# A change to a kernel

A Trainium2 kernel in Tile. Each change is traced through the code before it is run; then its result is given, and at the end why.

## The inputs

From the reference program:

~~~python
kernel_name = 'mk_adaln_ffn_d2_seqx_r8_82e8f0'
~~~

The reference program's inputs, by name, type and shape:

~~~text
x: float32 [8, 128, 512]
itok_B_0_7: int32 [8]
itok_B_3_7: int32 [8]
L0_cond_W: float32 [512, 512]
L0_cond_Wr: float32 [8, 512]
L0_cond_A: float32 [8, 16, 512]
L0_cond_B: float32 [8, 512, 16]
L0_ffn_qweight_gu: uint32 [64, 2752]
L0_ffn_qzeros_gu: uint32 [4, 344]
L0_ffn_scales_gu: float32 [4, 2752]
L0_ffn_g_idx_gu: int32 [512]
L0_ffn_qweight_down: uint32 [172, 512]
L0_ffn_qzeros_down: uint32 [10, 64]
L0_ffn_scales_down: float32 [10, 512]
L0_ffn_g_idx_down: int32 [1376]
L1_cond_weight: float32 [8, 512, 512]
L1_ffn_ln_w: float32 [512]
L1_ffn_gate_w: float32 [1792, 512]
L1_ffn_up_w: float32 [1792, 512]
L1_ffn_down_w: float32 [512, 1792]
~~~

## The kernel

This version passes the check below. Parts that the changes do not touch are left out, as marked.

~~~python
from contextlib import ExitStack
import numpy as np
import concourse.bacc as bacc
import concourse.bass as bass
import concourse.tile as tile
from concourse import mybir
from concourse._compat import with_exitstack
from concourse.bass_utils import run_bass_kernel_spmd
from concourse.engine_type import EngineType
from concourse.masks import make_identity
F32 = mybir.dt.float32
F32R = mybir.dt.float32r
I32 = mybir.dt.int32
U32 = mybir.dt.uint32
U16 = mybir.dt.uint16
BF16 = mybir.dt.bfloat16
AF = mybir.ActivationFunctionType
ALU = mybir.AluOpType
P = 128
B, T, D = 8, 128, 512
NT = B * T
TB = 512
NTB = NT // TB
NWARM = 13
KC = D // P
E, R = 8, 16
LANG_BIAS = 5.0
SCALING = 2.0
RMS_EPS = 1e-5
INTER0 = 1376
NW = INTER0 // 8
NJ0 = 11
CH0 = [P] * 10 + [INTER0 - 10 * P]
NG_GU = 4
NG_D = 10
BLOCKS0 = [(0, 4), (4, 8), (8, 11)]
INTER1 = 1792
NJ1 = INTER1 // P
BLOCKS1 = [(0, 4), (4, 8), (8, 11), (11, 14)]
EPS = 2.0**-12
HSCALE = 1.0 - 2.0**-13
FAR = 2.0**12
LEAST, MOST = 2.0**-60, 2.0**60
NGOOD = KC + NJ0 + 3 * (2 * NJ0 + KC)
def network(tc: tile.TileContext, a, out, by_groups, flag=None):
    with ExitStack() as ctx:
        network_in(ctx, tc, a, out, by_groups, flag)
def network_in(ctx, tc, a, out, by_groups, flag):
    nc = tc.nc
    const = ctx.enter_context(tc.tile_pool(name="const", bufs=1, side="left"))
    psum = ctx.enter_context(tc.tile_pool(name="psum", bufs=4, space=bass.MemoryType.PSUM))
    def pair(name):
        return psum.tile([P, 2, 512], F32, tag="ps", name=name)
    def bank(name):
        return pair(name)[:, 0, :]
    def banks_of(name, n):
        some = [pair(name) for _ in range(n // 2)]
        return [x[:, i, :] for x in some for i in range(2)]
    xT = const.tile([P, KC, NT], F32, name="xT")
    a3 = [const.tile([P, KC, NT], F32R, name=f"a{i}") for i in range(2)]
    cond_stack, h_stack, w1_stack, ad_stack = (ExitStack() for _ in range(4))
    cp = cond_stack.enter_context(tc.tile_pool(name="cond", bufs=1, side="right"))
    def split(x, hld, scaled=False, low_on=None):
        hi, lo, di = hld
        nc.scalar.activation(hi, x, AF.Copy, scale=HSCALE)
        low = x if scaled else lo
        (low_on or nc.vector).tensor_tensor(low, x, hi.bitcast(F32), ALU.subtract)
        if scaled:
            nc.scalar.activation(lo, x, AF.Copy, scale=1.0 / EPS)
        else:
            low = lo.bitcast(F32)
        nc.vector.scalar_tensor_tensor(di, low, -1.0 / EPS, hi.bitcast(F32), ALU.mult, ALU.add)
    def products(banks, pairs):
        b0, b1 = banks
        n = len(pairs)
        for i, (w, r) in enumerate(pairs):
            nc.tensor.matmul(b1, lhsT=w[2], rhs=r[2], start=(i == 0), stop=(i == n - 1))
        for h in range(2):
            for i, (w, r) in enumerate(pairs):
                nc.tensor.matmul(
                    b0, lhsT=w[h], rhs=r[h], start=(h == 0 and i == 0), stop=(h == 1 and i == n - 1)
                )
    def behind(inst, other):
        info = mybir.DependencyInfo(mybir.DependencyClass.NoSync, mybir.DependencyReason.SCHED_ONLY)
        tc.add_manual_dep(inst.ins, other.ins.name, info, reason="order")
    def joined(out, banks, tmp, add=None):
        nc.scalar.activation(tmp, banks[1], AF.Copy, scale=-EPS)
        if add is not None:
            nc.gpsimd.tensor_tensor(tmp, tmp, add, ALU.add)
        nc.vector.scalar_tensor_tensor(out, banks[0], 1.0 + EPS, tmp, ALU.mult, ALU.add)
    xsrc = a["xT"].rearrange("(c p) t -> p c t", p=P)
    wa = cp.tile([P, KC, E + E * R], F32, name="wa")
    wT = cp.tile([P, KC, D], F32, name="wT")
    bT = cp.tile([P, D], F32, name="bT")
    g_idx = const.tile([P, KC + NJ0], I32, name="g_idx")
    ids = const.tile([P, 2, B], I32, name="ids")
    shifts = const.tile([P, 2], U16, name="shifts")
    def load_x(c, tb):
        cols = slice(tb * TB, (tb + 1) * TB)
        (nc.sync, nc.scalar)[c % 2].dma_start(out=xT[:, c, cols], in_=xsrc[:, c, cols])
    nc.sync.dma_start(out=wa, in_=a["WA"])
    for c in (1, 0, 3, 2):
        load_x(c, 0)
    for half, eng in enumerate((nc.sync, nc.scalar)):
        cs = slice(2 * half, 2 * half + 2)
        eng.dma_start(out=wT[:, cs, :], in_=a["WT"][:, cs, :])
# ... lines 107 to 114 left out
    ones = cp.tile([P, TB], BF16, name="ones")
    nc.vector.memset(ones, 1.0)
    idle = bank("idle")
    for _ in range(NWARM):
        nc.tensor.matmul(idle, lhsT=ones[:, :P], rhs=ones, start=True, stop=True)
    iota_p = const.tile([P, 1], I32, name="iota_p")
    nc.gpsimd.iota(iota_p, pattern=[[0, 1]], base=0, channel_multiplier=1)
    iota_e = const.tile([P, E], I32, name="iota_e")
    nc.gpsimd.iota(iota_e, pattern=[[1, E]], base=0, channel_multiplier=0)
    ident = const.tile([P, P], F32, name="ident")
    make_identity(nc, ident)
    eps = const.tile([P, 1], F32, name="eps")
    nc.gpsimd.memset(eps, RMS_EPS)
    ln_w = const.tile([P, KC], F32, name="ln_w")
    def in_range(dst, src, n, name):
        wrap = const.tile(list(src.shape), F32, name=f"wrap_{name}")
        nc.vector.tensor_scalar(wrap, src, 0.0, float(n), ALU.is_lt, ALU.mult)
        nc.vector.tensor_tensor(wrap, wrap, src, ALU.add)
        nc.vector.tensor_scalar(dst, wrap, 0.0, float(n - 1), ALU.max, ALU.min)
    idx = const.tile([P, KC + NJ0], I32, name="idx")
    row1 = const.tile([P, B], I32, name="row1")
    def indices():
        in_range(idx[:, :KC], g_idx[:, :KC], NG_GU, "gu")
        in_range(idx[:, KC:], g_idx[:, KC:], NG_D, "d")
        lora = const.tile([P, B], F32, name="lora")
        in_range(lora, ids[:, 1, :], E, "l1")
        nc.vector.scalar_tensor_tensor(
            row1, lora, float(P), iota_p.to_broadcast([P, B]), ALU.mult, ALU.add
        )
    def gather(dst, table, at):
        return nc.gpsimd.indirect_dma_start(
            out=dst,
            out_offset=None,
            in_=table,
            in_offset=bass.IndirectOffsetOnAxis(ap=at, axis=0),
        )
# ... lines 151 to 153 left out
        for i, ps in enumerate(banks_of("experts", TB // T // 2)):
# ... lines 155 to 167 left out
    def gated(tb, banks):
        nb = TB // T
        ct = lambda shape, name, dt=F32: cp.tile(shape, dt, tag=name, bufs=2, name=name)
# ... lines 171 to 173 left out
        for i, ps in enumerate(banks):
# ... lines 175 to 197 left out
        for i, ps in enumerate(banks):
# ... lines 199 to 206 left out
    def base_of(tb):
        got = banks_of("base", KC)
        for m in range(KC):
            for c in range(KC):
                nc.tensor.matmul(
                    got[m],
                    lhsT=wT[:, c, m * P : (m + 1) * P],
                    rhs=xT[:, c, tb * TB : (tb + 1) * TB],
                    start=(c == 0),
                    stop=False,
                )
        return got
    def low_rank(base, hg):
        pg = bank("hgT")
        for i in range(TB // T):
            nc.tensor.transpose(pg[:, i * T : (i + 1) * T], hg[:, i, :], ident)
        hgT = cp.tile([P, TB], F32, tag="hgT", bufs=2, name="hgT_sb")
        nc.scalar.copy(hgT, pg)
        for m in range(KC):
            nc.tensor.matmul(
                base[m], lhsT=bT[:, m * P : (m + 1) * P], rhs=hgT, start=False, stop=True
            )
    def nibble(dst, src, s):
        nc.vector.tensor_scalar(dst, src, 4 * s, 15, ALU.logical_shift_right, ALU.bitwise_and)
    def own_nibble(dst, src, k):
        nc.vector.tensor_scalar(
            dst, src, shifts[: dst.shape[0], k // 10 : k // 10 + 1], 15,
            ALU.logical_shift_right, ALU.bitwise_and,
        )
    def zeros_gu(zq, qz, s, j0, j1):
        w = CH0[j0] // 8
        dst = zq.rearrange("p a j (s i) -> p a j s i", s=8)[:, :, :, s, :]
        src = qz[:, s // 4, :, 16 * j0 : 16 * j0 + (j1 - j0) * w]
        nibble(dst, src.rearrange("p a (j i) -> p a j i", i=w), s % 4)
    def zeros_d(zq, qz, r):
        nibble(zq[:, :, r * P : (r + 1) * P], qz, r)
    def differences(dst, wq, zq):
        nc.vector.scalar_tensor_tensor(dst, wq, 1.0, zq, ALU.subtract, ALU.subtract)
    def quantised(dst, wq, zq, n):
        differences(
            dst.rearrange("p c (h n) -> p (c h) n", n=n), wq.rearrange("p c (h n) -> p (c h) n", n=n), zq
        )
    def by_groups_of_scales():
        gu_stack = ExitStack()
        gup = gu_stack.enter_context(tc.tile_pool(name="gup", bufs=1, side="left"))
        sc = const.tile([P, 2 * NJ0, NG_GU], F32, name="sc")
        scd = const.tile([P, KC, NG_D], F32, name="scd")
        qz = gup.tile([P, 2, 2 * KC, NW], U16, name="qz")
        qws, qwds, wqs, dqs, zqs, wds, h2 = {}, {}, {}, {}, {}, {}, {}
        queues = {"act": [], "dve": []}
        load = {"act": 0.0, "dve": 0.0}
        clock = [0.0]
        def load_qw(j0, j1):
            n0, n1 = 2 * P * j0, 2 * P * j0 + 2 * sum(CH0[j0:j1])
            t = gup.tile([P, KC, 4 * P], U16, tag="qw", bufs=2, name="qw")
            nc.sync.dma_start(out=t[:, :, : n1 - n0], in_=a["qw_gu"][:, :, n0:n1])
            for j in range(j0, j1):
                at = 2 * P * (j - j0)
                qws[j] = t[:, :, at : at + 2 * CH0[j]]
        pairs0 = [(j, min(j + 2, NJ0)) for j in range(0, NJ0, 2)]
        load_qw(*pairs0[0])
        nc.sync.dma_start(
            out=qz.rearrange("p h a w -> p (h a w)"), in_=a["qzb_gu"].partition_broadcast(P)
        )
        load_qw(*pairs0[1])
        nc.sync.dma_start(out=sc, in_=a["sc_gu_T"])
        nc.sync.dma_start(out=scd, in_=a["sc_d_T"])
        nc.sync.dma_start(out=ln_w, in_=a["ln_w"])
        qzd = gup.tile([P, NJ0, P], U16, name="qzd")
        nc.sync.dma_start(
            out=qzd.rearrange("p k n -> p (k n)"), in_=a["qzb_d"].partition_broadcast(P)
        )
        def charge(engine, us):
            load[engine] = max(load[engine], clock[0] - 0.3) + us
        def queue(engine, name, us, fn, first=False, at=0.0):
            q = queues[engine]
            q.insert(0 if first else len(q), (name, us, at, fn))
        def run(engine, i):
            name, us, _, fn = queues[engine].pop(i)
            charge(engine, us)
            fn()
        def pump(slack=0.4):
            for engine, q in queues.items():
                while load[engine] < clock[0] + slack:
                    now = max(load[engine], clock[0])
                    ready = [i for i, task in enumerate(q) if task[2] <= now]
                    if not ready:
                        break
                    run(engine, ready[0])
        def flush(name):
            for engine in ("act", "dve", "act", "dve"):
                while any(task[0] == name for task in queues[engine]):
                    run(engine, 0)
        def queue_zeros(j0, j1, name):
            w = CH0[j0]
            zq = gup.tile([P, 2 * KC, j1 - j0, w], U16, tag="zq", bufs=2, name="zq")
            for j in range(j0, j1):
                zqs[j] = zq[:, :, j - j0, :]
            for s in range(8):
                queue("dve", name, 0.1 + 0.06 * (j1 - j0), lambda s=s: zeros_gu(zq, qz, s, j0, j1))
        def queue_weights(j, name):
            n = CH0[j]
            wq = gup.tile([P, KC, 2 * n], U16, tag="wq", bufs=2, name="wq")
            dq = gup.tile([P, KC, 2 * n], F32R, tag="dq", bufs=4, name="dq")
# ... lines 311 to 319 left out
        def load_down(k0, k1):
            qwds[k0] = gup.tile([P, k1 - k0, D], U16, tag="qwd", bufs=2, name="qwd")
            nc.sync.dma_start(out=qwds[k0], in_=a["qw_d"][:, k0:k1, :])
        def queue_down(k0, k1, name):
            nk = k1 - k0
            wq = gup.tile([P, nk, D], U16, tag="wqd", bufs=1, name="wqd")
            zq = gup.tile([P, nk, D], U16, tag="zqd", bufs=1, name="zqd")
# ... lines 327 to 334 left out
            for k in range(k0, k1):
                wds[k] = hp.tile([P, D], F32R, tag="wd", bufs=4, name="wd")
# ... lines 337 to 341 left out
        ratio = const.tile([P, 2 * NJ0, NG_GU - 1], F32, name="ratio")
        ratio_d = const.tile([P, KC, NG_D - 1], F32, name="ratio_d")
        def ratios():
            for r, s in ((ratio, sc), (ratio_d, scd)):
                nc.vector.tensor_tensor(r, s[:, :, 1:], s[:, :, 1:], ALU.mult)
                nc.vector.tensor_scalar(r, r, LEAST**2, None, ALU.is_lt)
                nc.vector.tensor_tensor(r, r, s[:, :, 1:], ALU.add)
                nc.vector.reciprocal(r, r)
                nc.vector.tensor_tensor(r, r, s[:, :, :-1], ALU.mult)
        def rescale(ps, by):
            wide = ps.free_size() > 512
            cost = {"act": 1.12 if wide else 0.66, "dve": 1.2 if wide else 0.69}
            engine = min(cost, key=lambda e: max(load[e], clock[0]) + cost[e])
            charge(engine, cost[engine])
            if engine == "act":
                nc.scalar.activation(ps, ps, AF.Copy, scale=by)
            else:
                nc.vector.tensor_scalar(ps, ps, by, None, ALU.mult)
        def spent(n):
            clock[0] += 0.232 * n
        def gu_products(ps, j, half, c, tb):
            for i in range(2):
                nc.tensor.matmul(
                    ps,
                    lhsT=dqs[j][:, c, half, :],
                    rhs=a3[i][:, c, tb * TB : (tb + 1) * TB],
                    start=(c == 0 and i == 0),
                    stop=(i == 1),
                    skip_group_check=(c > 0),
                )
            spent(2)
        def gu_final(ps, j, half, sl, h, width):
            n = CH0[j]
            s = sc[:n, 2 * j + half, NG_GU - 1 :]
            if half == 0:
                charge("act", 0.1 + 0.001 * width)
                last_silu[0] = nc.scalar.activation(sl, ps, AF.Silu, scale=s)
            else:
                charge("dve", 0.15 + 0.00105 * width)
                nc.vector.scalar_tensor_tensor(h, ps, s, sl, ALU.mult, ALU.mult)
        def queue_split(j, h, hi, lo, width):
            us = 0.1 + 0.001 * width
            def low():
                nc.vector.tensor_tensor(lo, h, hi.bitcast(F32), ALU.subtract)
            def high():
                nc.scalar.activation(hi, h, AF.Copy, scale=HSCALE)
                queue("dve", f"h{j}", us, low, first=True, at=load["act"] + 0.3)
            queue("act", f"h{j}", us, high, first=True, at=clock[0] + 0.6)
        def h_tiles(j):
            n = CH0[j]
            sl = gup.tile([P, 2, TB], F32, tag="sl", bufs=2, name="sl")[:n]
            h = gup.tile([P, 2, TB], F32, tag="h", bufs=2, name="h")[:n]
            h2[j] = [hp.tile([P, 2, TB], F32R, tag=f"h{i}", bufs=4, name=f"h{i}")[:n] for i in range(2)]
            return sl, h
        def gate_up_pair(j0, j1):
            sums = {(j, half): pair(("gate", "up")[half])[: CH0[j]] for j in (j0, j1) for half in range(2)}
            tiles = {j: h_tiles(j) for j in (j0, j1)}
            for c in range(KC):
                for (j, half), ps in sums.items():
                    for tb in range(NTB):
                        gu_products(ps[:, tb], j, half, c, tb)
                    if c < KC - 1:
                        rescale(ps, ratio[: CH0[j], 2 * j + half, c : c + 1])
                    else:
                        sl, h = tiles[j]
                        gu_final(ps, j, half, sl, h, 1024)
                        if half == 1:
                            queue_split(j, h, *h2[j], 1024)
                    pump()
        def gate_up_one(j):
            sums = [pair(name)[: CH0[j]] for name in ("gate", "up")]
            sl, h = h_tiles(j)
            for c in range(KC):
                for tb in range(NTB):
                    for half, ps in enumerate(sums):
                        gu_products(ps[:, tb], j, half, c, tb)
                        if c < KC - 1:
                            rescale(ps[:, tb], ratio[: CH0[j], 2 * j + half, c : c + 1])
                        else:
                            gu_final(ps[:, tb], j, half, sl[:, tb], h[:, tb], TB)
                            if half == 1:
                                queue_split(j, h[:, tb], *(x[:, tb] for x in h2[j]), TB)
                        pump()
        def down(k0, k1):
            sums = [pair("down") for _ in range(KC)]
            last = k1 == NJ0
            for k in range(k0, k1):
                n = CH0[k]
                ends = k == k1 - 1
                group = min(k, NG_D - 1)
                def one(m, tb):
                    for i in range(2):
                        nc.tensor.matmul(
                            sums[m][:, tb],
                            lhsT=wds[k][:n, m * P : (m + 1) * P],
                            rhs=h2[k][i][:, tb],
                            start=(k == k0 and i == 0),
                            stop=(i == 1),
                            skip_group_check=(k > k0),
                        )
                    spent(2)
                def final(x, m, ps):
                    charge("dve", 0.15 + 0.00105 * ps.free_size())
                    nc.vector.scalar_tensor_tensor(x, ps, scd[:, m, group : group + 1], x, ALU.mult, ALU.add)
                if last and ends:
                    for tb in range(NTB):
                        for m in range(KC):
                            one(m, tb)
                            final(xT[:, m, tb * TB : (tb + 1) * TB], m, sums[m][:, tb])
                            pump()
                    continue
                for m in range(KC):
                    for tb in range(NTB):
                        one(m, tb)
                    if ends:
                        final(xT[:, m, :].rearrange("p (b t) -> p b t", b=2), m, sums[m])
                    elif min(k + 1, NG_D - 1) > group:
                        rescale(sums[m], ratio_d[:, m, k : k + 1])
                    pump()
        def split_condition(tb, base):
            cols = slice(tb * TB, (tb + 1) * TB)
            for m in range(KC):
                hi, lo = (x[:, m, cols] for x in a3)
                nc.scalar.activation(hi, base[m], AF.Copy, scale=HSCALE)
                nc.vector.tensor_tensor(lo, base[m], hi.bitcast(F32), ALU.subtract)
        def verdict():
            want = const.tile([P, KC + NJ0], I32, name="want")
# ... lines 469 to 471 left out
            good = const.tile([P, NGOOD], F32, name="good")
# ... lines 473 to 475 left out
            for name, op in (("least", ALU.min), ("most", ALU.max)):
                t = ends[name] = const.tile([P, ns], F32, name=name)
# ... lines 478 to 483 left out
            count = const.tile([P, 2], F32, name="count")
# ... lines 485 to 487 left out
        with tc.manual_schedule(engines={EngineType.PE, EngineType.DVE, EngineType.Activation}):
# ... lines 489 to 509 left out
            hp = h_stack.enter_context(tc.tile_pool(name="h0", bufs=1, side="right"))
# ... lines 511 to 543 left out
    def in_float32():
        gp_stack = ExitStack()
        work = pools["work"] = ctx.enter_context(tc.tile_pool(name="work", bufs=3, side="left"))
        gp = gp_stack.enter_context(tc.tile_pool(name="gp", bufs=1, side="left"))
        ax = gp.tile([P, KC, NT], F32, name="ax")
        for tb in range(NTB):
# ... lines 550 to 556 left out
        h0 = h_stack.enter_context(tc.tile_pool(name="h0", bufs=1, side="right")).tile([P, NJ0, NT], F32, name="h0")
        sg = gp.tile([P, KC, 2 * INTER0], F32, name="sg")
        qz = gp.tile([P, 2, 2 * KC, NW], U16, name="qz")
# ... lines 560 to 564 left out
        for j in range(NJ0):
            n = CH0[j]
            cols = slice(2 * P * j, 2 * P * j + 2 * n)
            qw, wq = (gp.tile([P, KC, 2 * n], U16, tag=x, bufs=2, name=x) for x in ("qw", "wq"))
            zq = gp.tile([P, 2 * KC, 1, n], U16, tag="zq", bufs=2, name="zq")
            w = gp.tile([P, KC, 2 * n], F32, tag="w", bufs=2, name="w")
# ... lines 571 to 576 left out
            for tb in range(NTB):
# ... lines 578 to 588 left out
                t = work.tile([P, TB], F32, tag="t0", bufs=2, name="t0")[:n]
# ... lines 590 to 592 left out
        with tc.tile_pool(name="gd", bufs=1, side="left") as gd:
            wd = gd.tile([P, NJ0, D], F32, name="wd")
            qzd = gd.tile([P, NJ0, P], U16, name="qzd")
            qwd = gd.tile([P, NJ0, D], U16, name="qwd")
            nc.sync.dma_start(out=qwd, in_=a["qw_d"])
            for k in range(NJ0):
# ... lines 599 to 602 left out
                wq, zq = (gd.tile([P, 1, D], U16, tag=x, bufs=2, name=x) for x in ("wq", "zq"))
                dq = gd.tile([P, D], F32, tag="dq", bufs=2, name="dq")
# ... lines 605 to 625 left out
        open_l1()
    w3, w1s, wgus, pools = {}, {}, {}, {}
    last_silu = [None]
    def load_w1(b):
        w1s[b] = pools["w1"].tile([P, KC * D], F32, tag="w1", bufs=3, name="w1")
        gather(w1s[b], a["w1"], row1[:, b : b + 1])
    def load_wgu(j):
        wgus[j] = pools["l1"].tile([P, KC, 2 * P], F32, tag="wgu", bufs=2, name="wgu")
        nc.sync.dma_start(out=wgus[j], in_=a["wgu1"][j])
    def prepare(j):
        raw = wgus.pop(j)
        w3[j] = []
        for half in range(2):
            t = [pools["l1"].tile([P, KC, P], F32R, tag=f"w{i}", bufs=4, name=f"w{i}") for i in range(3)]
            split(raw[:, :, half * P : (half + 1) * P], t, low_on=nc.gpsimd)
            w3[j].append(t)
        if j + 2 < NJ1:
            load_wgu(j + 2)
    def first_w1():
        pools["w1"] = w1_stack.enter_context(tc.tile_pool(name="w1", bufs=1, side="right"))
        for b in range(3):
            load_w1(b)
    def open_l1():
        if "work" not in pools:
            pools["work"] = ctx.enter_context(tc.tile_pool(name="work", bufs=3, side="left"))
        pools["l1"] = ctx.enter_context(tc.tile_pool(name="l1", bufs=1, side="left"))
        pools["ad"] = ad_stack.enter_context(tc.tile_pool(name="ad", bufs=1, side="left"))
        a3.append(pools["l1"].tile([P, KC, NT], F32R, name="a2"))
        for j in range(2):
            load_wgu(j)
    if by_groups:
        by_groups_of_scales()
    else:
        in_float32()
    h_stack.close()
    root = const.tile([P, 1], F32, name="root")
    behind(nc.scalar.activation(root, eps, AF.Sqrt), last_silu[0])
    prepare(0)
    prepare(1)
    work, ad = pools["work"], pools["ad"]
    def one_of_two(j, tb, n, half):
        cols = slice(tb * TB, (tb + 1) * TB)
        name = ("gate", "up")[half]
        sums = pair(name)[:n]
        banks = [sums[:, i, :] for i in range(2)]
        w = w3[j][half]
        products(banks, [([x[:, c] for x in w], [x[:, c, cols] for x in a3]) for c in range(KC)])
        t = work.tile([P, TB], F32, tag=f"t{half}", bufs=2, name=f"t{half}")[:n]
        joined(t, banks, t)
        if half == 0:
            last_silu[0] = nc.scalar.activation(t, t, AF.Silu)
        return t
    def gate_up(j, tb, n, out, between=None):
        gate = one_of_two(j, tb, n, 0)
        if between is not None:
            between()
        up = one_of_two(j, tb, n, 1)
        out = up if out is None else out
        nc.vector.tensor_tensor(out, gate, up, ALU.mult)
        return out
    last_root = [None]
    def adapt(b):
        ps = bank("adapt")
        wt = w1s.pop(b)
        for c in range(KC):
            nc.tensor.matmul(
                ps,
                lhsT=xT[:, c, b * T : (b + 1) * T],
                rhs=wt[:, c * D : (c + 1) * D],
                start=(c == 0),
                stop=(c == KC - 1),
            )
        sq = work.tile([P, D], F32, tag="t0", bufs=2, name="sq")
        ss = ad.tile([P, 1], F32, tag="ss", bufs=3, name="ss")
        nc.scalar.activation(sq, ps, AF.Square, accum_out=ss)
        last_root[0] = nc.scalar.activation(ss, ss, AF.Sqrt, bias=eps, scale=1.0 / D)
        nc.vector.reciprocal(ss, ss)
        nx = work.tile([P, D], F32, tag="t1", bufs=2, name="nx")
        nc.vector.tensor_scalar(nx, ps, ss, None, ALU.mult)
        return nx
    def normed(b, nx):
        pt = bank("nxT")
        for c in range(KC):
            nc.tensor.transpose(pt[:, c * T : (c + 1) * T], nx[:, c * P : (c + 1) * P], ident)
        raw = ad.tile([P, KC, T], F32, tag="raw", bufs=2, name="raw")
        nc.vector.tensor_tensor(
            raw,
            pt.rearrange("p (c t) -> p c t", c=KC),
            ln_w[:, :, None].to_broadcast([P, KC, T]),
            ALU.mult,
        )
        split(raw, [x[:, :, b * T : (b + 1) * T] for x in a3], scaled=True)
    prev = None
    for b in range(B):
        nx = adapt(b)
        if b + 3 < B:
            load_w1(b + 3)
        if prev is not None:
            normed(b - 1, prev)
        prev = nx
    behind(nc.scalar.activation(root, root, AF.Silu), last_root[0])
    h00 = gate_up(0, 0, P, None, between=lambda: normed(B - 1, prev))
    ad_stack.close()
    w1_stack.close()
    f1 = ctx.enter_context(tc.tile_pool(name="f1", bufs=1, side="right"))
    fh = ctx.enter_context(tc.tile_pool(name="fh", bufs=1, side="left"))
    d3, h3 = {}, {}
    def prepare_down(j):
        raw = f1.tile([P, D], F32, tag="wd", bufs=2, name="wd1")
        nc.sync.dma_start(out=raw, in_=a["wd1"][:, j, :])
        d3[j] = [f1.tile([P, D], F32R, tag=f"d{i}", bufs=4, name=f"d{i}") for i in range(3)]
        split(raw, d3[j], scaled=True, low_on=nc.gpsimd)
    def gate_up3(j, tb):
        h = h00 if (j, tb) == (0, 0) else gate_up(j, tb, P, None)
        h3[j, tb] = [fh.tile([P, TB], F32R, tag=f"h{i}", bufs=9, name=f"h{i}") for i in range(3)]
        split(h, h3[j, tb])
    def down(tb, j0, j1, last, hold):
        cols = slice(tb * TB, (tb + 1) * TB)
        b1 = banks_of("down1d", KC)
        b0 = banks_of("down1", KC)
        parts = [range(j0, j1 - 1), range(j1 - 1, j1)] if hold else [range(j0, j1)]
        def passes(ps, m, js, which):
            for i, (n, j) in enumerate((n, j) for n in which for j in js):
                nc.tensor.matmul(
                    ps[m],
                    lhsT=d3[j][n][:, m * P : (m + 1) * P],
                    rhs=h3[j, tb][n],
                    start=(i == 0 and js[0] == j0),
                    stop=(i == len(which) * len(js) - 1 and js[-1] == j1 - 1),
                )
        for js in parts:
            for m in range(KC):
                passes(b1, m, js, (2,))
            for m in range(KC):
                passes(b0, m, js, (0, 1))
        for m in range(KC):
            tmp = f1.tile([P, TB], F32, tag="dt", bufs=4, name="dt")
            joined(xT[:, m, cols], (b0[m], b1[m]), tmp, add=xT[:, m, cols])
            if last:
                eng = (nc.scalar, nc.sync)[m % 2]
                eng.dma_start(out=out[m * P : (m + 1) * P, cols], in_=xT[:, m, cols])
    for j0, j1 in BLOCKS1:
        order = [(j, tb) for j in range(j0, j1) for tb in range(NTB)]
        if j0 == 0:
            order[1], order[2] = order[2], order[1]
        for j, tb in order:
            if tb == 0:
                prepare_down(j)
            gate_up3(j, tb)
            if tb == 1 and j + 1 < j1 and j + 2 < NJ1:
                prepare(j + 2)
        for tb in range(NTB):
            down(tb, j0, j1, j1 == NJ1, hold=(tb == 0))
            if tb == 0 and j1 + 1 < NJ1:
                prepare(j1 + 1)
@with_exitstack
def adaln_ffn_kernel(ctx: ExitStack, tc: tile.TileContext, a, out):
    nc = tc.nc
    outer = ctx.enter_context(tc.tile_pool(name="outer", bufs=1, side="left"))
    flag = outer.tile([P, 1], I32, name="flag")
    network(tc, a, out, True, flag)
    again = nc.values_load(flag[:1, :], min_val=0, max_val=1)
    with tc.If(again > 0, preferred_fallthrough_block=False, name="again"):
        network(tc, a, out, False)
def hidden_order(w, axis):
    return by_nibbles(w, axis, [16] * KC)
def by_nibbles(w, axis, words):
    w = np.moveaxis(np.asarray(w), axis, 0)
    parts, at = [], 0
    for n in words:
        part = w[at : at + 8 * n]
        parts.append(part.reshape(n, 8, *w.shape[1:]).swapaxes(0, 1).reshape(part.shape))
        at += 8 * n
    return np.moveaxis(np.concatenate(parts), 0, axis)
def x_order(w, axis):
    w = np.moveaxis(np.asarray(w), axis, 0)
    rest = w.shape[1:]
    w = np.moveaxis(w.reshape(64, 2, 4, *rest), (2, 1), (0, 1)).reshape(D, *rest)
    return np.moveaxis(w, 0, axis)
def x_order_undone(w):
    return np.moveaxis(w.reshape(4, 2, 64, -1), (0, 1), (2, 1)).reshape(D, -1)
def pairs(w):
    w = np.ascontiguousarray(w).astype("<u4").view("<u2")
    return w.reshape(w.shape[0], -1, 2).transpose(0, 2, 1)
def inner_order(w, axis):
    return by_nibbles(w, axis, [n // 8 for n in CH0])
def by_partition(qw, words):
    halves = pairs(qw)
    chunks_, at = [], 0
    for n in words:
        part = np.concatenate([halves[at : at + n, s // 4] for s in range(8)])
        chunks_.append(np.pad(part, ((0, P - len(part)), (0, 0)), mode="edge"))
        at += n
    return np.stack(chunks_, axis=1)
def by_output(s):
    s = np.pad(s, ((0, 0), (0, -s.shape[1] % P)), mode="edge")
    return s.reshape(len(s), -1, P).transpose(2, 1, 0)
def gate_up_order(w):
    n = w.shape[0]
    gate, up = (inner_order(h, 1) for h in (w[:, :INTER0], w[:, INTER0:]))
    cols = []
    for j, width in enumerate(CH0):
        cols += [gate[:, P * j : P * j + width], up[:, P * j : P * j + width]]
    return np.concatenate(cols, axis=1).reshape(n, 2 * INTER0)
def chunks(w):
    return w.reshape(-1, P, w.shape[1]).transpose(1, 0, 2)
# ... lines 832 to 838 left out
    gate, up = (i[k].reshape(NJ1, P, KC, P).transpose(0, 3, 2, 1) for k in ("L1_ffn_gate_w", "L1_ffn_up_w"))
# ... lines 840 to 869 left out
def kernel(**inputs):
# ... lines 871 to 873 left out
    for name, v in laid.items():
        arrays[f"in_{name}"] = v
        aps[name] = nc.dram_tensor(
            f"in_{name}", v.shape, mybir.dt.from_np(v.dtype), kind="ExternalInput"
        ).ap()
    out = nc.dram_tensor("out_0", (D, NT), F32, kind="ExternalOutput").ap()
# ... lines 880 to 885 left out
~~~

## The check

Each version is built for the chip and then run in the instruction-level simulator with its race detector on. The run must end, and the outputs must be finite and agree with the reference within bounds. A version can fail by a data race, a semaphore race, a deadlock, NaN or inf, wrong values, a read of memory that it has not written, or a refusal by the build. The simulator fills memory that was never written with NaN and refuses most reads of bytes that still belong to an earlier tile. Tile gives a tile its slot at its first write; tiles of one tag take their slots in the order in which the code first writes them, while other ready work may be reordered; a deadlock over slots is found when the kernel is built. The race detector takes semaphore waits and drains, with what follows from them, as order. Queue order serves between TensorE's matmuls and transposes, except in the row-tile case below; on another engine it does not order a compute instruction's write after an earlier compute instruction's read, whatever the distance. It also counts as data races, when nothing orders them, two engines on one PSUM bank and 32-partition quadrant, reads included; two matmuls from different row tiles of one tiling mode into one bank and quadrant; and two Pool instructions in which different Q7 cores both read or both write the same 16 partitions, the cores being counted from each operand's start partition. A wait on an engine's compute instruction covers its earlier compute instructions. Most reads of SBUF or PSUM bytes last written under another tensor's name are refused, padding included.

## Change 1, to the kernel above

~~~diff
--- before.py
+++ after.py
@@ -39,6 +39,7 @@
 BLOCKS1 = [(0, 4), (4, 8), (8, 11), (11, 14)]
 EPS = 2.0**-12
 HSCALE = 1.0 - 2.0**-13
+DSCALE = -EPS / (1.0 + EPS)
 FAR = 2.0**12
 LEAST, MOST = 2.0**-60, 2.0**60
 NGOOD = KC + NJ0 + 3 * (2 * NJ0 + KC)
@@ -60,34 +61,60 @@
     a3 = [const.tile([P, KC, NT], F32R, name=f"a{i}") for i in range(2)]
     cond_stack, h_stack, w1_stack, ad_stack = (ExitStack() for _ in range(4))
     cp = cond_stack.enter_context(tc.tile_pool(name="cond", bufs=1, side="right"))
-    def split(x, hld, scaled=False, low_on=None):
-        hi, lo, di = hld
-        nc.scalar.activation(hi, x, AF.Copy, scale=HSCALE)
-        low = x if scaled else lo
-        (low_on or nc.vector).tensor_tensor(low, x, hi.bitcast(F32), ALU.subtract)
-        if scaled:
-            nc.scalar.activation(lo, x, AF.Copy, scale=1.0 / EPS)
-        else:
-            low = lo.bitcast(F32)
-        nc.vector.scalar_tensor_tensor(di, low, -1.0 / EPS, hi.bitcast(F32), ALU.mult, ALU.add)
-    def products(banks, pairs):
-        b0, b1 = banks
-        n = len(pairs)
-        for i, (w, r) in enumerate(pairs):
-            nc.tensor.matmul(b1, lhsT=w[2], rhs=r[2], start=(i == 0), stop=(i == n - 1))
-        for h in range(2):
-            for i, (w, r) in enumerate(pairs):
-                nc.tensor.matmul(
-                    b0, lhsT=w[h], rhs=r[h], start=(h == 0 and i == 0), stop=(h == 1 and i == n - 1)
-                )
     def behind(inst, other):
         info = mybir.DependencyInfo(mybir.DependencyClass.NoSync, mybir.DependencyReason.SCHED_ONLY)
         tc.add_manual_dep(inst.ins, other.ins.name, info, reason="order")
-    def joined(out, banks, tmp, add=None):
-        nc.scalar.activation(tmp, banks[1], AF.Copy, scale=-EPS)
-        if add is not None:
-            nc.gpsimd.tensor_tensor(tmp, tmp, add, ALU.add)
-        nc.vector.scalar_tensor_tensor(out, banks[0], 1.0 + EPS, tmp, ALU.mult, ALU.add)
+    queues = {"act": [], "dve": []}
+    load = {"act": 0.0, "dve": 0.0}
+    clock = [0.0]
+    def charge(engine, us):
+        load[engine] = max(load[engine], clock[0] - 0.3) + us
+    def took(engine, n):
+        return 0.1 + n / 1000 if engine == "act" else 0.15 + n / 950
+    def queue(engine, name, us, fn, first=False, at=0.0):
+        q = queues[engine]
+        q.insert(0 if first else len(q), (name, us, at, fn))
+    def run(engine, i):
+        name, us, _, fn = queues[engine].pop(i)
+        charge(engine, us)
+        fn()
+    def pump(slack=0.4):
+        for engine, q in queues.items():
+            while load[engine] < clock[0] + slack:
+                now = max(load[engine], clock[0])
+                ready = [i for i, task in enumerate(q) if task[2] <= now]
+                if not ready:
+                    break
+                run(engine, ready[0])
+    def flush(name):
+        for engine in ("act", "dve", "act", "dve"):
+            while any(task[0] == name for task in queues[engine]):
+                run(engine, 0)
+    def spent(n):
+        clock[0] += 0.2326 * n
+    def rescale(ps, by):
+        n = ps.free_size()
+        engine = min(load, key=lambda e: max(load[e], clock[0]) + took(e, n))
+        charge(engine, took(engine, n))
+        if engine == "act":
+            nc.scalar.activation(ps, ps, AF.Copy, scale=by)
+        else:
+            nc.vector.tensor_scalar(ps, ps, by, None, ALU.mult)
+    def queue_split(name, x, parts):
+        n = x.free_size()
+        hi, lo = parts[:2]
+        def low():
+            nc.vector.tensor_tensor(lo, x, hi.bitcast(F32), ALU.subtract)
+            if len(parts) == 3:
+                queue("dve", name, took("dve", n), diff, first=True)
+        def diff():
+            nc.vector.scalar_tensor_tensor(
+                parts[2], lo.bitcast(F32), -1.0 / EPS, hi.bitcast(F32), ALU.mult, ALU.add
+            )
+        def high():
+            nc.scalar.activation(hi, x, AF.Copy, scale=HSCALE)
+            queue("dve", name, took("dve", n), low, first=True, at=load["act"] + 0.3)
+        queue("act", name, took("act", n), high, first=True, at=clock[0] + 0.6)
     xsrc = a["xT"].rearrange("(c p) t -> p c t", p=P)
     wa = cp.tile([P, KC, E + E * R], F32, name="wa")
     wT = cp.tile([P, KC, D], F32, name="wT")
@@ -253,9 +280,6 @@
         scd = const.tile([P, KC, NG_D], F32, name="scd")
         qz = gup.tile([P, 2, 2 * KC, NW], U16, name="qz")
         qws, qwds, wqs, dqs, zqs, wds, h2 = {}, {}, {}, {}, {}, {}, {}
-        queues = {"act": [], "dve": []}
-        load = {"act": 0.0, "dve": 0.0}
-        clock = [0.0]
         def load_qw(j0, j1):
             n0, n1 = 2 * P * j0, 2 * P * j0 + 2 * sum(CH0[j0:j1])
             t = gup.tile([P, KC, 4 * P], U16, tag="qw", bufs=2, name="qw")
@@ -276,27 +300,6 @@
         nc.sync.dma_start(
             out=qzd.rearrange("p k n -> p (k n)"), in_=a["qzb_d"].partition_broadcast(P)
         )
-        def charge(engine, us):
-            load[engine] = max(load[engine], clock[0] - 0.3) + us
-        def queue(engine, name, us, fn, first=False, at=0.0):
-            q = queues[engine]
-            q.insert(0 if first else len(q), (name, us, at, fn))
-        def run(engine, i):
-            name, us, _, fn = queues[engine].pop(i)
-            charge(engine, us)
-            fn()
-        def pump(slack=0.4):
-            for engine, q in queues.items():
-                while load[engine] < clock[0] + slack:
-                    now = max(load[engine], clock[0])
-                    ready = [i for i, task in enumerate(q) if task[2] <= now]
-                    if not ready:
-                        break
-                    run(engine, ready[0])
-        def flush(name):
-            for engine in ("act", "dve", "act", "dve"):
-                while any(task[0] == name for task in queues[engine]):
-                    run(engine, 0)
         def queue_zeros(j0, j1, name):
             w = CH0[j0]
             zq = gup.tile([P, 2 * KC, j1 - j0, w], U16, tag="zq", bufs=2, name="zq")
@@ -348,17 +351,6 @@
                 nc.vector.tensor_tensor(r, r, s[:, :, 1:], ALU.add)
                 nc.vector.reciprocal(r, r)
                 nc.vector.tensor_tensor(r, r, s[:, :, :-1], ALU.mult)
-        def rescale(ps, by):
-            wide = ps.free_size() > 512
-            cost = {"act": 1.12 if wide else 0.66, "dve": 1.2 if wide else 0.69}
-            engine = min(cost, key=lambda e: max(load[e], clock[0]) + cost[e])
-            charge(engine, cost[engine])
-            if engine == "act":
-                nc.scalar.activation(ps, ps, AF.Copy, scale=by)
-            else:
-                nc.vector.tensor_scalar(ps, ps, by, None, ALU.mult)
-        def spent(n):
-            clock[0] += 0.232 * n
         def gu_products(ps, j, half, c, tb):
             for i in range(2):
                 nc.tensor.matmul(
@@ -374,19 +366,11 @@
             n = CH0[j]
             s = sc[:n, 2 * j + half, NG_GU - 1 :]
             if half == 0:
-                charge("act", 0.1 + 0.001 * width)
+                charge("act", took("act", width))
                 last_silu[0] = nc.scalar.activation(sl, ps, AF.Silu, scale=s)
             else:
-                charge("dve", 0.15 + 0.00105 * width)
+                charge("dve", took("dve", width))
                 nc.vector.scalar_tensor_tensor(h, ps, s, sl, ALU.mult, ALU.mult)
-        def queue_split(j, h, hi, lo, width):
-            us = 0.1 + 0.001 * width
-            def low():
-                nc.vector.tensor_tensor(lo, h, hi.bitcast(F32), ALU.subtract)
-            def high():
-                nc.scalar.activation(hi, h, AF.Copy, scale=HSCALE)
-                queue("dve", f"h{j}", us, low, first=True, at=load["act"] + 0.3)
-            queue("act", f"h{j}", us, high, first=True, at=clock[0] + 0.6)
         def h_tiles(j):
             n = CH0[j]
             sl = gup.tile([P, 2, TB], F32, tag="sl", bufs=2, name="sl")[:n]
@@ -406,7 +390,7 @@
                         sl, h = tiles[j]
                         gu_final(ps, j, half, sl, h, 1024)
                         if half == 1:
-                            queue_split(j, h, *h2[j], 1024)
+                            queue_split(f"h{j}", h, h2[j])
                     pump()
         def gate_up_one(j):
             sums = [pair(name)[: CH0[j]] for name in ("gate", "up")]
@@ -420,7 +404,7 @@
                         else:
                             gu_final(ps[:, tb], j, half, sl[:, tb], h[:, tb], TB)
                             if half == 1:
-                                queue_split(j, h[:, tb], *(x[:, tb] for x in h2[j]), TB)
+                                queue_split(f"h{j}", h[:, tb], [x[:, tb] for x in h2[j]])
                         pump()
         def down(k0, k1):
             sums = [pair("down") for _ in range(KC)]
@@ -441,7 +425,7 @@
                         )
                     spent(2)
                 def final(x, m, ps):
-                    charge("dve", 0.15 + 0.00105 * ps.free_size())
+                    charge("dve", took("dve", ps.free_size()))
                     nc.vector.scalar_tensor_tensor(x, ps, scd[:, m, group : group + 1], x, ALU.mult, ALU.add)
                 if last and ends:
                     for tb in range(NTB):
@@ -632,15 +616,36 @@
     def load_wgu(j):
         wgus[j] = pools["l1"].tile([P, KC, 2 * P], F32, tag="wgu", bufs=2, name="wgu")
         nc.sync.dma_start(out=wgus[j], in_=a["wgu1"][j])
-    def prepare(j):
-        raw = wgus.pop(j)
-        w3[j] = []
-        for half in range(2):
-            t = [pools["l1"].tile([P, KC, P], F32R, tag=f"w{i}", bufs=4, name=f"w{i}") for i in range(3)]
-            split(raw[:, :, half * P : (half + 1) * P], t, low_on=nc.gpsimd)
-            w3[j].append(t)
-        if j + 2 < NJ1:
-            load_wgu(j + 2)
+    def weights(parts, raw, name=None):
+        hi, lo, di = parts
+        n = raw.free_size()
+        at = max(load.values())
+        tasks = [
+            ("act", lambda: nc.scalar.activation(hi, raw, AF.Copy, scale=HSCALE), 0.0),
+            ("act", lambda: nc.scalar.activation(raw, raw, AF.Copy, scale=1.0 / EPS), 0.0),
+            (
+                "dve",
+                lambda: nc.vector.scalar_tensor_tensor(
+                    lo, hi.bitcast(F32), -1.0 / EPS, raw, ALU.mult, ALU.add
+                ),
+                at + 2.5 * took("act", n),
+            ),
+            (
+                "dve",
+                lambda: nc.vector.tensor_tensor(di, hi.bitcast(F32), lo.bitcast(F32), ALU.subtract),
+                at + 2.5 * took("act", n),
+            ),
+        ]
+        for engine, fn, when in tasks:
+            if name is None:
+                fn()
+            else:
+                queue(engine, name, took(engine, n), fn, at=when)
+    def prepare(j, name=None):
+        w3[j] = [
+            pools["l1"].tile([P, KC, 2 * P], F32R, tag=f"w{i}", bufs=2, name=f"w{i}") for i in range(3)
+        ]
+        weights(w3[j], wgus.pop(j), name)
     def first_w1():
         pools["w1"] = w1_stack.enter_context(tc.tile_pool(name="w1", bufs=1, side="right"))
         for b in range(3):
@@ -660,29 +665,10 @@
     h_stack.close()
     root = const.tile([P, 1], F32, name="root")
     behind(nc.scalar.activation(root, eps, AF.Sqrt), last_silu[0])
-    prepare(0)
-    prepare(1)
-    work, ad = pools["work"], pools["ad"]
-    def one_of_two(j, tb, n, half):
-        cols = slice(tb * TB, (tb + 1) * TB)
-        name = ("gate", "up")[half]
-        sums = pair(name)[:n]
-        banks = [sums[:, i, :] for i in range(2)]
-        w = w3[j][half]
-        products(banks, [([x[:, c] for x in w], [x[:, c, cols] for x in a3]) for c in range(KC)])
-        t = work.tile([P, TB], F32, tag=f"t{half}", bufs=2, name=f"t{half}")[:n]
-        joined(t, banks, t)
-        if half == 0:
-            last_silu[0] = nc.scalar.activation(t, t, AF.Silu)
-        return t
-    def gate_up(j, tb, n, out, between=None):
-        gate = one_of_two(j, tb, n, 0)
-        if between is not None:
-            between()
-        up = one_of_two(j, tb, n, 1)
-        out = up if out is None else out
-        nc.vector.tensor_tensor(out, gate, up, ALU.mult)
-        return out
+    for j in range(2):
+        prepare(j)
+        load_wgu(j + 2)
+    l1, work, ad = pools["l1"], pools["work"], pools["ad"]
     last_root = [None]
     def adapt(b):
         ps = bank("adapt")
@@ -714,7 +700,12 @@
             ln_w[:, :, None].to_broadcast([P, KC, T]),
             ALU.mult,
         )
-        split(raw, [x[:, :, b * T : (b + 1) * T] for x in a3], scaled=True)
+        hi, lo, di = (x[:, :, b * T : (b + 1) * T] for x in a3)
+        nc.scalar.activation(hi, raw, AF.Copy, scale=HSCALE)
+        nc.vector.tensor_tensor(lo, raw, hi.bitcast(F32), ALU.subtract)
+        nc.vector.scalar_tensor_tensor(
+            di, lo.bitcast(F32), -1.0 / EPS, hi.bitcast(F32), ALU.mult, ALU.add
+        )
     prev = None
     for b in range(B):
         nx = adapt(b)
@@ -724,60 +715,121 @@
             normed(b - 1, prev)
         prev = nx
     behind(nc.scalar.activation(root, root, AF.Silu), last_root[0])
-    h00 = gate_up(0, 0, P, None, between=lambda: normed(B - 1, prev))
-    ad_stack.close()
     w1_stack.close()
     f1 = ctx.enter_context(tc.tile_pool(name="f1", bufs=1, side="right"))
-    fh = ctx.enter_context(tc.tile_pool(name="fh", bufs=1, side="left"))
+    load["act"] = load["dve"] = clock[0]
     d3, h3 = {}, {}
-    def prepare_down(j):
-        raw = f1.tile([P, D], F32, tag="wd", bufs=2, name="wd1")
-        nc.sync.dma_start(out=raw, in_=a["wd1"][:, j, :])
-        d3[j] = [f1.tile([P, D], F32R, tag=f"d{i}", bufs=4, name=f"d{i}") for i in range(3)]
-        split(raw, d3[j], scaled=True, low_on=nc.gpsimd)
-    def gate_up3(j, tb):
-        h = h00 if (j, tb) == (0, 0) else gate_up(j, tb, P, None)
-        h3[j, tb] = [fh.tile([P, TB], F32R, tag=f"h{i}", bufs=9, name=f"h{i}") for i in range(3)]
-        split(h, h3[j, tb])
-    def down(tb, j0, j1, last, hold):
-        cols = slice(tb * TB, (tb + 1) * TB)
-        b1 = banks_of("down1d", KC)
-        b0 = banks_of("down1", KC)
-        parts = [range(j0, j1 - 1), range(j1 - 1, j1)] if hold else [range(j0, j1)]
-        def passes(ps, m, js, which):
-            for i, (n, j) in enumerate((n, j) for n in which for j in js):
+    def gu_sums(ps, j, half, tb, which):
+        for i in which:
+            for c in range(KC):
                 nc.tensor.matmul(
-                    ps[m],
-                    lhsT=d3[j][n][:, m * P : (m + 1) * P],
-                    rhs=h3[j, tb][n],
-                    start=(i == 0 and js[0] == j0),
-                    stop=(i == len(which) * len(js) - 1 and js[-1] == j1 - 1),
+                    ps,
+                    lhsT=w3[j][i][:, c, half * P : (half + 1) * P],
+                    rhs=a3[i][:, c, tb * TB : (tb + 1) * TB],
+                    start=(i == 2 and c == 0),
+                    stop=(c == KC - 1 and i != 0),
+                    skip_group_check=(i != 2),
                 )
-        for js in parts:
+        spent(KC * len(which))
+    def gu_done(ps, half, sl, h):
+        n = ps.free_size()
+        if half == 0:
+            charge("act", took("act", n))
+            nc.scalar.activation(sl, ps, AF.Silu, scale=1.0 + EPS)
+        else:
+            charge("dve", took("dve", n))
+            nc.vector.scalar_tensor_tensor(h, ps, 1.0 + EPS, sl, ALU.mult, ALU.mult)
+    def gate_up(j, together=True, between=None):
+        sums = [pair(name) for name in ("gate", "up")]
+        sl = f1.tile([P, 2, TB], F32, name="sl")
+        h = f1.tile([P, 2, TB], F32, name="h")
+        h3[j] = [f1.tile([P, 2, TB], F32R, tag=f"h{i}", bufs=4, name=f"h{i}") for i in range(3)]
+        for tbs in [slice(0, 2)] if together else [slice(0, 1), slice(1, 2)]:
+            for which in ((2,), (0, 1)):
+                for half in range(2):
+                    for tb in range(tbs.start, tbs.stop):
+                        gu_sums(sums[half][:, tb], j, half, tb, which)
+                    if half == 1:
+                        flush(f"h{j - 1}")
+                    if which == (2,):
+                        rescale(sums[half][:, tbs], DSCALE)
+                    else:
+                        gu_done(sums[half][:, tbs], half, sl[:, tbs], h[:, tbs])
+                    pump()
+            if between is not None:
+                between()
+                between = None
+        queue_split(f"h{j}", h, h3[j])
+    def load_down(j0, j1):
+        raws = {}
+        for k0 in range(j0, j1, 2):
+            k1 = min(k0 + 2, j1)
+            raws[k0, k1] = f1.tile([P, 2, D], F32, tag="wd", bufs=2, name="wd1")[:, : k1 - k0]
+            nc.sync.dma_start(out=raws[k0, k1], in_=a["wd1"][:, k0:k1, :])
+        return raws
+    def prepare_down(raws):
+        for (k0, k1), raw in raws.items():
+            t = [f1.tile([P, 2, D], F32R, tag=f"d{i}", bufs=2, name=f"d{i}")[:, : k1 - k0] for i in range(3)]
+            for k in range(k0, k1):
+                d3[k] = [x[:, k - k0] for x in t]
+            weights(t, raw, "down")
+    def down(j0, j1):
+        sums = [pair("down") for _ in range(KC)]
+        last = j1 == NJ1
+        def one(m, tb, j, which):
+            for i in which:
+                nc.tensor.matmul(
+                    sums[m][:, tb],
+                    lhsT=d3[j][i][:, m * P : (m + 1) * P],
+                    rhs=h3[j][i][:, tb],
+                    start=(i == 2 and j == j0),
+                    stop=(j == j1 - 1 and i != 0),
+                    skip_group_check=(i != 2),
+                )
+            spent(len(which))
+        def done(m, x, ps):
+            charge("dve", took("dve", ps.free_size()))
+            nc.vector.scalar_tensor_tensor(x, ps, 1.0 + EPS, x, ALU.mult, ALU.add)
+        for js in (range(j0, j1 - 1), range(j1 - 1, j1)):
             for m in range(KC):
-                passes(b1, m, js, (2,))
+                for j in js:
+                    for tb in range(NTB):
+                        one(m, tb, j, (2,))
+                if j1 - 1 in js:
+                    rescale(sums[m], DSCALE)
+                pump()
+        halves = [slice(0, 1), slice(1, 2)] if last else [slice(0, 2)]
+        for tbs in halves:
             for m in range(KC):
-                passes(b0, m, js, (0, 1))
-        for m in range(KC):
-            tmp = f1.tile([P, TB], F32, tag="dt", bufs=4, name="dt")
-            joined(xT[:, m, cols], (b0[m], b1[m]), tmp, add=xT[:, m, cols])
-            if last:
-                eng = (nc.scalar, nc.sync)[m % 2]
-                eng.dma_start(out=out[m * P : (m + 1) * P, cols], in_=xT[:, m, cols])
-    for j0, j1 in BLOCKS1:
-        order = [(j, tb) for j in range(j0, j1) for tb in range(NTB)]
-        if j0 == 0:
-            order[1], order[2] = order[2], order[1]
-        for j, tb in order:
-            if tb == 0:
-                prepare_down(j)
-            gate_up3(j, tb)
-            if tb == 1 and j + 1 < j1 and j + 2 < NJ1:
-                prepare(j + 2)
-        for tb in range(NTB):
-            down(tb, j0, j1, j1 == NJ1, hold=(tb == 0))
-            if tb == 0 and j1 + 1 < NJ1:
-                prepare(j1 + 1)
+                for tb in range(tbs.start, tbs.stop):
+                    for j in range(j0, j1):
+                        one(m, tb, j, (0, 1))
+                x = xT[:, m, :].rearrange("p (b t) -> p b t", b=NTB)[:, tbs]
+                done(m, x, sums[m][:, tbs])
+                if last:
+                    cols = slice(tbs.start * TB, tbs.stop * TB)
+                    eng = (nc.scalar, nc.sync)[m % 2]
+                    eng.dma_start(out=out[m * P : (m + 1) * P, cols], in_=xT[:, m, cols])
+                pump()
+    with tc.manual_schedule(engines={EngineType.PE, EngineType.DVE, EngineType.Activation}):
+        for j0, j1 in BLOCKS1:
+            for j in range(j0, j1):
+                if j > 0 and j + 1 < NJ1:
+                    prepare(j + 1, f"w{j + 1}")
+                    if j + 3 < NJ1:
+                        load_wgu(j + 3)
+                if j == j0:
+                    prepare_down(load_down(j0, j1))
+                flush(f"w{j}")
+                if j == 0:
+                    gate_up(0, together=False, between=lambda: normed(B - 1, prev))
+                    ad_stack.close()
+                else:
+                    gate_up(j)
+            flush("down")
+            for j in range(j0, j1):
+                flush(f"h{j}")
+            down(j0, j1)
 @with_exitstack
 def adaln_ffn_kernel(ctx: ExitStack, tc: tile.TileContext, a, out):
     nc = tc.nc
~~~

### Trace

1. Diff in order.
- `DSCALE` is a new constant.
- `split`, `products` and `joined` are removed. `queues`, `load`, `clock`, `charge`, `queue`, `run`, `pump`, `flush`, `spent`, `rescale` and `queue_split` move to network level, with `took` as the cost model.
- The group path calls `took` and the new `queue_split(name, x, parts)`.
- `weights` builds four tasks (two ACT, two DVE). `prepare` uses tags w0..w2, `[P, KC, 2*P]`, bufs=2.
- `normed` splits without scaling.
- `gate_up` uses two PSUM pairs, `sl`, `h` and tags h0..h2 with bufs=4. It rescales the third product in PSUM by `DSCALE` and then accumulates onto it.
- `load_down` and `prepare_down` use tags wd and d0..d2 with bufs=2. `down` uses four pairs and `halves`.
- The layer-1 loop runs under `manual_schedule` for PE, DVE and Activation.

2. Arithmetic of the split. `weights` forms hi = x·HSCALE, raw = x/EPS, lo = raw − hi/EPS = (x−hi)/EPS, and di = hi − lo. The activations have lo' = x − hi and di' = hi − lo'/EPS. The sum is b1·DSCALE + hi·hi' + lo·lo', all times 1+EPS. The di·di' cross terms are −lo·hi' − hi·lo'/EPS, besides hi·hi' and lo·lo'/EPS. Times −EPS this restores EPS·lo·hi' + hi·lo', with the remainder absorbed by 1+EPS. The algebra holds, provided the four tasks run in their listed order.

3. PSUM accumulation. Does a rescale in the middle of a group lose the `has_written` bits? The first matmul has `start=(i == 2 and c == 0)` and later ones have start false. The Trainium skill (PSUM) says VectorE and ScalarE writes leave the bits alone, and a matmul without the flag adds where the bit is set. The third-product matmuls set the bits on those columns, so the rescaled value is added to. Each (half, tb) has its own bank, since a `[P, 2, 512]` pair puts each tb in a 2 KiB bank. Closed.

4. Space. f1 holds sl 4, h 4, h0..h2 48, wd 8 and d0..d2 24, which is 88 KiB. l1 holds wgu 8, w0..w2 24 and a2 16, which is 48. xT and the first two a3 tiles are 48, work is 8 and ad's raw is 4. That makes 196 KiB plus a few KiB of small constants, against about 208. Before the change this part was about 194. It fits.

5. `normed(B - 1, prev)` runs inside gate_up(0) after the third product of tb 0, which reads columns 0..511. It writes columns 896..1023, read only by the tb=1 pass that comes later. Its own PSUM bank is a third pair of the four. Closed.

6. Are a weight's DVE tasks always emitted after its ACT tasks? Both ACT tasks carry time 0.0. The DVE tasks carry `at + 2.5 * took("act", n)`, a time and not a link to the ACT tasks. `pump` runs an engine's task only while `load[engine] < clock[0] + slack`, so ACT can be held back while DVE goes on. The trips need numbers. For n=1024, took is 1.124 on ACT and 1.228 on DVE; for n=512 it is 0.612 and 0.689. Both loads are set to the clock, taken as 0.

7. j=0: `prepare_down` queues A1 A2 B1 B2 on ACT and A3 A4 B3 B4 on DVE at 2.81.
- Clock 0.930: rescale on ACT (1.242), A1 runs (2.366). DVE has nothing ready.
- Clock 1.861: rescale on DVE (2.250). Nothing is pumped.
- Clock 3.722: Silu (4.034), A2 (5.158), then A3 (4.650).
- Clock 5.582: final on DVE (5.971), B1 (6.406), A4 (7.199).
- Clock 6.513: rescale on ACT (7.018). No pump.
- Clock 7.443: rescale on ACT (7.755), B2 (8.879), B3 (8.427). B3 follows B2, in the same pump.
- Clock 9.304: Silu (9.616), B4 (10.232).
- Clock 11.165: final on DVE (11.554). `queue_split("h0", ...)` puts high at the front of ACT.
The order holds on this trip, narrowly.

8. j=1: `prepare(2, "w2")` has at = 11.554, so W3 and W4 carry 14.364. ACT holds [high, W1, W2], DVE holds [W3, W4].
- Half 0 of (2,): clock 13.026. ACT is the cheaper rescale (14.150 against 14.254), so its load is 12.726+1.124 = 13.850, above 13.426. ACT pumps nothing. DVE sees now=13.026, before 14.364.
- Half 1: clock 14.886. `flush("h0")` runs high (15.710), low (15.814) and diff (17.042). Rescale goes to ACT (16.834). The limit is 15.286, so neither engine pumps.
- Half 0 of (0, 1): clock 18.608. `gu_done` charges ACT to 18.308+1.124 = 19.432. The limit is 19.008, so ACT pumps nothing and W1 and W2 stay queued. DVE has 17.042 < 19.008, now=18.608, and W3 with 14.364 is ready. `run("dve", 0)` emits W3.

9. Could W1 have been emitted elsewhere? Nothing calls `flush("w2")` until j=2, and `flush("h0")` pops only high, which stands at index 0. So W1 is still in the queue. W3 is `scalar_tensor_tensor(lo, hi.bitcast(F32), -1.0 / EPS, raw, ...)`, where hi is the new w0 tile of j=2. No instruction has written it under that name. The slot rotates from w3[0], whose bytes belong to an older tile. raw is also still unscaled, as W2 has not run. All margins are 0.4 or more on the ACT side and about 4 on the task's time, so rounding does not alter this. The choice is made while the kernel is traced, so it is the same on every schedule.

10. Remaining places. `load_wgu(4)` precedes the readers of wgu 2 in code, but SP is outside the manual engines and those readers need nothing from wgu 4, so no cycle forms there. Flushes preserve the ACT-then-DVE prefix order. `down` after `flush("down")` and the `h` flushes has its operands emitted. The final output DMAs follow `done` on the same xT columns, and Tile tracks that.

11. Weighing. The certain fault is W3 of j=2 reading a hi tile with no earlier write. Wrong values from the unscaled raw would come only after that read. A slot cycle between W3 and the later W1 is possible if the builder refuses to place an unwritten tile, but the printed lines do not show it. The forecast is a refused read of unwritten or stale tile bytes.

Verdict before the run: it reads memory that it has not written, or goes out of bounds (chance of passing: 4 in 100).

### Result

The version read memory that it had not written, or went out of bounds.

~~~text
RuntimeError: Attempt to read data for sbuf tensor w0_1623 (id: 220) accessed memory that's potentially conflicting with
  - w0_1320 (line 646, id: 162)
~~~

## Trying a fix

Steps 8 and 9 found it. The message's `w0_1623` (id 220) is the unwritten `hi` that W3 reads; `w0_1320` (id 162, made at line 646) owned those bytes. A repair can make both DVE tasks exist only after the second ACT task, as `queue_split` does.

~~~diff
--- before.py
+++ after.py
@@ -620,26 +620,22 @@
         hi, lo, di = parts
         n = raw.free_size()
-        at = max(load.values())
         tasks = [
-            ("act", lambda: nc.scalar.activation(hi, raw, AF.Copy, scale=HSCALE), 0.0),
-            ("act", lambda: nc.scalar.activation(raw, raw, AF.Copy, scale=1.0 / EPS), 0.0),
-            (
-                "dve",
-                lambda: nc.vector.scalar_tensor_tensor(
-                    lo, hi.bitcast(F32), -1.0 / EPS, raw, ALU.mult, ALU.add
-                ),
-                at + 2.5 * took("act", n),
+            lambda: nc.scalar.activation(hi, raw, AF.Copy, scale=HSCALE),
+            lambda: nc.scalar.activation(raw, raw, AF.Copy, scale=1.0 / EPS),
+            lambda: nc.vector.scalar_tensor_tensor(
+                lo, hi.bitcast(F32), -1.0 / EPS, raw, ALU.mult, ALU.add
             ),
-            (
-                "dve",
-                lambda: nc.vector.tensor_tensor(di, hi.bitcast(F32), lo.bitcast(F32), ALU.subtract),
-                at + 2.5 * took("act", n),
-            ),
+            lambda: nc.vector.tensor_tensor(di, hi.bitcast(F32), lo.bitcast(F32), ALU.subtract),
         ]
-        for engine, fn, when in tasks:
-            if name is None:
+        def scaled():
+            tasks[1]()
+            for fn in tasks[2:]:
+                queue("dve", name, took("dve", n), fn, at=load["act"] + 0.3)
+        if name is None:
+            for fn in tasks:
                 fn()
-            else:
-                queue(engine, name, took(engine, n), fn, at=when)
+        else:
+            queue("act", name, took("act", n), tasks[0])
+            queue("act", name, took("act", n), scaled)
     def prepare(j, name=None):
         w3[j] = [
~~~

W3 and W4 enter the DVE queue only when `scaled` has emitted W2, and W1 stands before it, so no pump can overtake them. `flush` empties ACT before DVE and so still finds the new tasks. Tiles and space totals stay the same, and the failing version already built. The remaining risk is the changed fixed engine order, with `load_wgu(j + 3)` still traced before queued readers of its slot, or a race or wrong value that the early stop hid. Chance of passing: 84 in 100.

The patched version passed the check.

The pass confirms that the two DVE tasks now follow both ACT tasks as emitted, and that `load_wgu(j + 3)`, traced before the queued readers of its slot, is accepted; the race or wrong value that the forecast feared did not show. It does not confirm the modelled times, and the patched version was not run on a chip. The patch cures the fault and keeps the change; it also takes the tasks' ready time from ACT's load when `scaled` runs, in place of the time fixed in `weights`.

## Why change 1 failed

The deciding rule comes from the code and the message: issue order must put the write of a tile before its read, and a cost model does not guarantee that. Before the change `split` emitted its instructions directly, one after the other, so no queue could part them.

A chip would be harmed too (not run): `lo` would be computed from stale `hi` and unscaled `raw`, because the program itself has the wrong order.

The trace in hindsight. The forecast was right. Step 8 decided it, with step 9 ruling out an earlier emission of the ACT tasks. The algebra of step 2 and the clocks and loads of steps 7 and 8 hold when recounted.

Step 5 puts `normed(B - 1, prev)` after the third product of tb 0. In the code `between()` stands after the loop over `which`, so it runs after both passes of tb 0; the conclusion is unchanged.

Step 9 says that all margins on the ACT side are 0.4 or more. That holds for the pumps of step 8, but the choice of ACT for that step's first rescale, 14.150 against 14.254, has a margin of 0.104. Rounding does not reach that either, so the conclusion stands.

Step 6 sets the starting clock to 0, a harmless offset, because both loads are set to the same clock. Step 11 left open a slot cycle at build; the message shows that the build got through and the read was refused. Step 10 closed the `load_wgu(4)` order partly on how Tile treats SP; the patched version keeps those lines and passed. The unscaled `raw` that steps 9 and 11 named is gone there too.

To carry over. When work for several engines is emitted from software queues gated by modelled times, check that a consumer can be emitted only after its producer. Queueing the consumer when the producer is emitted is one way, and flushing the producer first is another. Run the cost model by hand over the second and later trips, where other charges hold the producer's engine back.
